# A change to a kernel

A Trainium2 kernel in raw Bass. Each change is traced through the code before it is run; then its result is given, and at the end why.

## The inputs

From the reference program:

~~~python
kernel_name = 'mk_cond_seq_d2_seqx_r8_66cf1c'
~~~

The reference program's inputs, by name, type and shape:

~~~text
x: float32 [32, 128, 128]
cond_256: float32 [32, 32]
fside_BxS_0: float32 [32, 128]
L0_cond_norm_w: float32 [128, 32]
L0_cond_up_w: float32 [1024, 128]
L0_cond_down_w: float32 [128, 512]
L1_cond_W_t1: float32 [128, 32]
L1_cond_b_t1: float32 [128]
L1_cond_W_t2: float32 [128, 128]
L1_cond_b_t2: float32 [128]
L1_cond_W_c: float32 [768, 128]
L1_cond_b_c: float32 [768]
L1_cond_W_qkv: float32 [384, 128]
L1_cond_b_qkv: float32 [384]
L1_cond_W_o: float32 [128, 128]
L1_cond_b_o: float32 [128]
L1_cond_W_f1: float32 [512, 128]
L1_cond_b_f1: float32 [512]
L1_cond_W_f2: float32 [128, 512]
L1_cond_b_f2: float32 [128]
~~~

## The kernel

This version passes the check below. Parts that the changes do not touch are left out, as marked.

~~~python
from contextlib import ExitStack
import numpy as np
import concourse.bass as bass
from concourse import mybir
F32 = mybir.dt.float32
BF16 = mybir.dt.bfloat16
ALU = mybir.AluOpType
ACT = mybir.ActivationFunctionType
X_AXIS = mybir.AxisListType.X
P = 128
B = 32
D = 128
C = 32
FF = 512
FC = FF // P
NH = 16
DH = D // NH
GRP = 4
GT = GRP * P
NG = B // GRP
NQ = 4
HQ = NH // NQ
VW = 32
Q_PART = [0, 0, 0, 1, 1, 2]
K_PART = [0, 1, 2, 0, 1, 0]
K_MAX = DH * len(Q_PART)
K_EXP = K_MAX + 3
BF16_ONES = float(np.array([0x3F803F80], np.uint32).view(np.float32)[0])
ROUND = 1.5 * 2.0 ** 23
EARLY = dict(up=2 * FF, down=FF, eye=P, scale_fside=B, b_t1=1, b_t2=1, t2=D)
LATE = dict(cw=6 * D, b_c=6, wq=D, wk=D, wv=D, wo=D, f1=FF, f2=FF, b_q=1, b_k=1, b_v=1, b_o=1,
            b_f1=FC, b_f2=1)
def columns(widths):
    at, out = 0, {}
    for name, w in widths.items():
        out[name] = (at, at + w)
        at += w
    return out, at
EARLY_AT, EARLY_W = columns(EARLY)
LATE_AT, LATE_W = columns(LATE)
class Count:
    def __init__(self, eng, i, width):
        self.eng, self.i, self.width, self.kept = eng, i, width, {}
        self.static = isinstance(i, int)
    def at(self, c, times=1, plus=0, now=False):
        by, add = self.width * times, c * times + plus
        if self.static:
            return by * self.i + add
        if (by, add) not in self.kept:
            self.kept[by, add] = self.eng.snap(self.i * by + add)
            if now:
                self.eng.to_reg(self.kept[by, add])
        return self.kept[by, add]
    def per(self, width):
        other = Count(self.eng, self.i, width)
        other.kept = self.kept
        return other
    def live(self, c, total):
        return not self.static or 0 <= self.width * self.i + c < total
def passes(eng, width, first, last, total, body):
    for i in range(first):
        body(Count(eng, i, width))
    with eng.Fori(first, last) as i:
        body(Count(eng, i, width))
    for i in range(last, total):
        body(Count(eng, i, width))
def build(nc, x, early, late, cond, out):
    x_d = x.rearrange("b t d -> t b d")
    out_d = out.rearrange("b t d -> t b d")
    with ExitStack() as ctx:
        def sb(name, shape, dt=F32):
            return ctx.enter_context(nc.sbuf_tensor(name, shape, dt))
        def sem(name):
            return ctx.enter_context(nc.semaphore(name))
        def sems(name, n):
            return [sem(f"{name}{k}") for k in range(n)]
# ... lines 77 to 80 left out
        def we(name):
            a, b = EARLY_AT[name]
            return w_early[:, a:b]
        def wl(name):
            a, b = LATE_AT[name]
            return w_late[:, a:b]
        eye = we("eye")
# ... lines 88 to 117 left out
        stats = sb("stats", [P, GRP, 6])
        mv = sb("mv", [P, GRP, 2])
        var_e = sb("var_e", [P, GRP])
        rstd = sb("rstd", [P, GRP])
        xc = sb("xc", [P, GRP, D])
        xn = sb("xn", [P, GRP, D])
        h1T = sb("h1T", [D, GRP, P])
        q_f = sb("q_f", [D, GT])
        k_f = sb("k_f", [D, GT])
        q_rest = sb("q_rest", [D, GT])
        k_rest = sb("k_rest", [D, GT])
        q_part = sb("q_part", [D, 3, GT], BF16)
        k_part = sb("k_part", [D, 3, GT], BF16)
        q_st = [sb(f"q_st{n}", [64, NH, GT], BF16) for n in range(2)]
        k_st = [sb(f"k_st{n}", [64, NH, GT], BF16) for n in range(2)]
        v_aug = sb("v_aug", [P, 2, GRP, NH, VW])
        mx = sb("mx", [P, 2, NH])
        m_rest = sb("m_rest", [P, NH])
# ... lines 136 to 139 left out
        o_inv = sb("o_inv", [P, NQ, HQ])
        o_tok = sb("o_tok", [P, NQ, HQ, DH])
        oT = sb("oT", [D, B * P])
        projT = sb("projT", [D, GRP, P])
# ... lines 144 to 146 left out
        psum = ctx.enter_context(nc.psum_tensor("psum", [P, 8, 512], F32))
        def bank(n):
            return psum[:, n, :]
        x_loaded, early_loaded, late_loaded, cond_loaded = sem("x_loaded"), sem("early_loaded"), sem("late_loaded"), sem("cond_loaded")
        const_set, half_set, eye_b_set, kv_const_set = sem("const_set"), sem("half_set"), sem("eye_b_set"), sem("kv_const_set")
        scale0_mm, scale0_set, t1_mm, t1_set, t2_mm, t2_set, c_set, mods_mm, mods_set = (
            sem(n) for n in ("scale0_mm", "scale0_set", "t1_mm", "t1_set", "t2_mm", "t2_set", "c_set", "mods_mm", "mods_set"))
        wabs_set, wabs_mm, wstep_set, winv_set, wrnd_set, wint_set, wtern_set, wternT_mm, wternT_set = (
            sem(n) for n in ("wabs_set", "wabs_mm", "wstep_set", "winv_set", "wrnd_set", "wint_set", "wtern_set", "wternT_mm", "wternT_set"))
        ssq_act, ssq_dve, ms_set, rstd0_set = sem("ssq_act"), sem("ssq_dve"), sem("ms_set"), sem("rstd0_set")
        a_xn, a_xT, a_h0T, a_gate_mm, a_val_mm, a_gate, a_hid, a_amax, a_qstep, a_qscale, a_ystep, a_hrnd, a_hint, a_hintT_mm, a_hintT, a_y_mm, a_x1 = (
            sem("a_" + n) for n in ("xn", "xT", "h0T", "gate_mm", "val_mm", "gate", "hid", "amax", "qstep", "qscale", "ystep", "hrnd", "hint", "hintT_mm", "hintT", "y_mm", "x1"))
        g_stats, g_mv, g_var, g_rstd, g_xc, g_xn, g_xT, g_h1T, g_q_mm, g_k_mm, g_v_mm, g_q, g_k, g_v, g_split = (
            sem("g_" + n) for n in ("stats", "mv", "var", "rstd", "xc", "xn", "xT", "h1T", "q_mm", "k_mm", "v_mm", "q", "k", "v", "split"))
        g_q_split, g_k_split, q_stacked, k_stacked = sem("g_q_split"), sem("g_k_split"), sem("q_stacked"), sem("k_stacked")
        b_s, b_max, b_s2, b_exp, b_av = (sems("b_" + n, NQ) for n in ("s", "max", "s2", "exp", "av"))
        b_m1, b_mrest, b_m2, b_m, b_mT_mm, b_mT, m_stacked, b_oraw, b_o4, b_oinv, b_otok, b_oT_mm, b_oT = (
            sem("b_" + n) for n in ("m1", "mrest", "m2", "m", "mT_mm", "mT", "m_stacked", "oraw", "o4", "oinv", "otok", "oT_mm", "oT"))
        c_proj_mm, c_proj, c_res_mm, c_x2, c_stats, c_mv, c_var, c_rstd, c_xc, c_xn, c_xT, c_h2T, c_f2_mm, c_yT, c_y_mm, c_out, stored = (
            sem("c_" + n) for n in ("proj_mm", "proj", "res_mm", "x2", "stats", "mv", "var", "rstd", "xc", "xn", "xT", "h2T", "f2_mm", "yT", "y_mm", "out", "stored"))
        c_f1_mm, c_gelu = sems("c_f1_mm", FC), sems("c_gelu", FC)
        block = ctx.enter_context(nc.Block())
        def mm(o, w, m, start=True, stop=True):
            return nc.tensor.matmul(o, w, m, start=start, stop=stop)
        def tile_cols(t, off, n=1):
            return t[:, off:off + n * D] if isinstance(off, int) else t[:, bass.ds(off, n * D)]
        def col(t, c):
            return t[:, c:c + 1] if isinstance(c, int) else t[:, bass.ds(c, 1)]
        @block.sync
        def _(sp):
            sp.dma_start(w_cond[:, :], cond).then_inc(cond_loaded, 16)
            for g in range(0, NG, 2):
                sp.dma_start(x_tok[:, g * GT:(g + 2) * GT], x_d[:, g * GRP:(g + 2) * GRP, :]).then_inc(x_loaded, 16)
            sp.dma_start(w_late[:, :], late).then_inc(late_loaded, 16)
            def stack_q(g, rows):
                for r in rows:
                    sp.dma_start(q_st[g % 2][DH * r:DH * r + DH, :, :], q_part[:, Q_PART[r], :]).then_inc(q_stacked, 16)
            def stack_k(g, rows):
                for r in rows:
                    sp.dma_start(k_st[g % 2][DH * r:DH * r + DH, :, :], k_part[:, K_PART[r], :]).then_inc(k_stacked, 16)
            def attention(t):
                two = t.per(2)
                for j in range(8):
                    b = j - 8
                    g = (j + 1) // 4 - 1
                    stacks = two.live(g, NG)
                    def send_max():
                        if t.live(b + 1, B):
                            n = (b + 1) % 8
                            transposed = t.at(b + 2, now=True)
                            sp.wait_ge(b_mT, transposed)
                            sp.dma_start(q_st[n // 4][K_MAX:K_EXP, :, (n % 4) * P:(n % 4 + 1) * P],
                                         m_T[:, n % 2, :]).then_inc(m_stacked, 16)
                    if j % 4 == 3:
                        send_max()
                        if stacks:
                            ready, exps_done = two.at(g + 1, now=True), t.at(b + 1, now=True)
                            sp.wait_ge(g_q, ready)
                            if two.live(g - 2, NG):
                                sp.wait_ge(b_s2[3], exps_done)
                            stack_q(g, [0, 1, 2])
                    elif j % 4 == 0:
                        if stacks:
                            ready = two.at(g + 1, now=True)
                            sp.wait_ge(g_q_split, ready)
                            stack_q(g, [3])
                        send_max()
                        if stacks:
                            stack_q(g, [4, 5])
                            sp.wait_ge(g_k, ready)
                            stack_k(g, [0, 3, 5])
                    elif j % 4 == 1:
                        if stacks:
                            ready = two.at(g + 1, now=True)
                            sp.wait_ge(g_k_split, ready)
                            stack_k(g, [1])
                        send_max()
                        if stacks:
                            stack_k(g, [4, 2])
                    else:
                        send_max()
            sp.wait_ge(kv_const_set, 4)
            passes(sp, 8, 2, 4, 5, attention)
            def store(t):
                if t.live(-3, NG):
                    g = t.at(-3, GRP, now=True)
                    sp.wait_ge(c_out, t.at(-2))
                    dst = out_d[:, g:g + GRP, :] if t.static else out_d[:, bass.ds(g, GRP), :]
                    sp.dma_start(dst, out_t[:, :, :]).then_inc(stored, 16)
            passes(sp, 1, 4, 8, NG + 3, store)
            sp.wait_ge(stored, 16 * NG)
        @block.tensor
        def _(pe):
            pe.wait_ge(cond_loaded, 16)
# ... lines 241 to 260 left out
            def gated_mlp(t):
                for j in range(4):
# ... lines 263 to 268 left out
                    if t.live(j, B):
                        pe.wait_ge(a_xn, t.at(j + 1))
                        if t.live(j - 1, B):
                            pe.wait_ge(a_h0T, t.at(j))
                        nc.tensor.transpose(bank(0)[:, 0:P], xn0[:, j % 2, :], eye).then_inc(a_xT, 1)
                    if t.live(j - 3, B):
                        n = (j - 3) % 2
# ... lines 276 to 297 left out
            def scores(c, q, sem_, k_rows, base):
                qs, ks, t0 = q_st[c // 4], k_st[c // 4], (c % 4) * P
                for h in range(HQ):
                    qh, kh = qs[0:k_rows, q * HQ + h, t0:t0 + P], ks[0:k_rows, q * HQ + h, t0:t0 + P]
                    w, m = (qh, kh) if k_rows == K_MAX else (kh, qh)
                    last = mm(bank(base + q % 2)[:, h * P:(h + 1) * P], w, m)
                last.then_inc(sem_, 1)
            def attention(t):
                two = t.per(2)
                for j in range(8):
                    b, pb = j - 8, j - 6
                    on, pre = t.live(b, B), t.live(pb, B)
                    g = j // 4
                    def exp_pass(q):
                        if not on:
                            return
                        if q == 0:
                            pe.wait_ge(m_stacked, t.at(b + 1, 16))
                        if q >= 2:
                            pe.wait_ge(b_exp[q - 2], t.at(b + 1))
                        if q == 1 and t.live(b - 2, B):
                            pe.wait_ge(b_oT, t.at(b - 1))
                        scores(b % 8, q, b_s2[q], K_EXP, 2)
                    def max_pass(q):
                        if not pre:
                            return
                        if q == 0 and j % 4 == 2:
                            pe.wait_ge(q_stacked, two.at(g, 16 * len(Q_PART)))
                            pe.wait_ge(k_stacked, two.at(g, 16 * len(K_PART)))
                        if q >= 2:
                            pe.wait_ge(b_max[q - 2], t.at(pb + 1))
                        elif t.live(pb - 1, B):
                            pe.wait_ge(b_max[q + 2], t.at(pb))
                        scores(pb % 8, q, b_s[q], K_MAX, 0)
                    def weigh(q):
                        if not on:
                            return
                        pe.wait_ge(b_exp[q], t.at(b + 1))
                        if q == 0 and j % 4 == 0:
                            pe.wait_ge(g_v, two.at(g - 1))
                        for r in range(HQ):
                            last = mm(bank(4)[VW * r:VW * (r + 1), q * P:(q + 1) * P],
                                      v_aug[:, g % 2, b % 4, q * HQ + r, :], probs[:, q, r, :])
                        last.then_inc(b_av[q], 1)
                    def to_tokens(c):
                        pe.wait_ge(b_oraw, t.at(c + 1))
                        for s in range(NQ):
                            last = nc.tensor.transpose(bank(5)[:, s * P:(s + 1) * P], o_raw[:, s, :], eye)
                        last.then_inc(b_o4, 1)
                    def to_features(c):
                        pe.wait_ge(b_otok, t.at(c + 1))
                        nc.tensor.transpose(bank(7)[:, 0:P], o_tok[:, :, :, :].rearrange("p a b c -> p (a b c)"), eye).then_inc(b_oT_mm, 1)
                    exp_pass(0)
                    exp_pass(1)
                    max_pass(0)
                    if t.live(b + 1, B):
                        pe.wait_ge(b_m, t.at(b + 2))
                    max_pass(1)
                    if t.live(b + 1, B):
                        nc.tensor.transpose(bank(7).bitcast(BF16)[0:3 * NH, 0:P],
                                            m_part[:, (b + 1) % 2, :, :].rearrange("p a h -> p (a h)"),
                                            eye_b[:, :]).then_inc(b_mT_mm, 1)
                    if t.live(b - 1, B):
                        to_tokens(b - 1)
                    exp_pass(2)
                    if j % 4 == 2 and two.live(g, NG):
                        pe.wait_ge(g_h1T, two.at(g + 1))
                        mm(bank(6), wl("wq"), h1T[:, :, :]).then_inc(g_q_mm, 1)
                    if j % 4 == 3 and two.live(g, NG):
                        pe.wait_ge(g_q, two.at(g + 1))
                        mm(bank(6), wl("wk"), h1T[:, :, :]).then_inc(g_k_mm, 1)
                    if j % 4 == 1 and two.live(g - 1, NG):
                        pe.wait_ge(g_k, two.at(g))
                        for s in range(GRP):
                            last = mm(bank(6)[:, s * D:(s + 1) * D], h1T[:, s, :], wl("wv"))
                        last.then_inc(g_v_mm, 1)
                    weigh(0)
                    max_pass(2)
                    exp_pass(3)
                    weigh(1)
                    max_pass(3)
                    if t.live(b - 1, B):
                        if t.live(b + 1, B):
                            pe.wait_ge(b_mT, t.at(b + 2))
                        to_features(b - 1)
                    weigh(2)
                    if j % 4 == 1 and two.live(g, NG):
                        pe.wait_ge(g_xn, two.at(g + 1))
                        if two.live(g - 1, NG):
                            pe.wait_ge(g_v, two.at(g))
                        for s in range(GRP):
                            last = nc.tensor.transpose(bank(6)[:, s * P:(s + 1) * P], xn[:, s, :], eye)
                        last.then_inc(g_xT, 1)
                    weigh(3)
                    if t.static and t.i == B // 8 and j == 7:
                        to_tokens(b)
                        pe.wait_ge(b_oT, t.at(b))
                        to_features(b)
            passes(pe, 8, 2, 4, 5, attention)
            pe.wait_ge(b_oT, B)
            def mlp(t):
                def up(f):
                    if t.live(-2, NG):
                        if f == 0:
                            pe.wait_ge(c_h2T, t.at(-1))
                        if f >= 2:
                            pe.wait_ge(c_gelu[f - 2], t.at(-1))
                        elif t.live(-3, NG):
                            pe.wait_ge(c_gelu[f + 2], t.at(-2))
                        mm(bank(2 + f % 2), wl("f1")[:, f * P:(f + 1) * P], h2T).then_inc(c_f1_mm[f], 1)
                h2T = h1T[:, :, :]
                if t.live(0, NG):
                    if t.live(-1, NG):
                        pe.wait_ge(c_proj, t.at(0))
                    mm(bank(0), wl("wo"), tile_cols(oT, t.at(0, GT), GRP)).then_inc(c_proj_mm, 1)
                up(0)
                up(1)
# ... lines 415 to 444 left out
        def _(act):
            act.dma_start(w_early[:, :], early).then_inc(early_loaded, 16)
            act.wait_ge(t1_mm, 1)
            act.wait_ge(early_loaded, 16)
            nc.scalar.activation(t1[:, :], bank(1)[:, 0:B], ACT.Silu, bias=we("b_t1")).then_inc(t1_set, 1)
            act.wait_ge(t2_set, 1)
            nc.scalar.activation(c_act[:, :], t2[:, :], ACT.Silu).then_inc(c_set, 1)
            act.wait_ge(x_loaded, 16 * (NG // 2))
            with act.Fori(0, B // 2) as i:
                nc.scalar.activation(tile_cols(oT, i * D), tile_cols(x_tok, i * D), ACT.Square,
                                     accum_out=col(ssq, i)).then_inc(ssq_act, 1)
            def gated_mlp(t):
                for j in range(4):
                    if t.live(j - 1, B):
                        n = (j - 1) % 2
                        act.wait_ge(a_gate_mm, t.at(j))
                        if t.live(j - 3, B):
                            act.wait_ge(a_hid, t.at(j - 2))
                        nc.scalar.activation(gate[:, n, :], bank(1 + n), ACT.Gelu).then_inc(a_gate, 1)
                    if t.live(j, B):
                        act.wait_ge(a_xT, t.at(j + 1))
                        if t.live(j - 2, B):
                            act.wait_ge(a_val_mm, t.at(j - 1))
                        nc.scalar.activation(h0T[:, j % 2, :], bank(0)[:, 0:P], ACT.Copy,
                                             scale=col(scale0, t.at(j))).then_inc(a_h0T, 1)
                    if t.live(j - 2, B):
                        n = (j - 2) % 2
                        act.wait_ge(a_qscale, t.at(j - 1))
                        if t.live(j - 4, B):
                            act.wait_ge(a_hint, t.at(j - 3))
                        nc.scalar.activation(hrnd[:, n, :], hid[:, n, :], ACT.Copy, bias=ROUND,
                                             scale=qscale[:, (j - 2) % 4:(j - 2) % 4 + 1]).then_inc(a_hrnd, 1)
            act.wait_ge(scale0_set, 1)
            passes(act, 4, 2, 8, 9, gated_mlp)
            act.wait_ge(late_loaded, 16)
            def attention(t):
                two = t.per(2)
                for j in range(8):
# ... lines 483 to 485 left out
                    def save_raw(c):
                        act.wait_ge(b_av[3], t.at(c + 1))
                        nc.scalar.copy(o_raw[:, :, :].rearrange("p a b -> p (a b)"), bank(4)).then_inc(b_oraw, 1)
                    def save_features(c):
                        act.wait_ge(b_oT_mm, t.at(c + 1))
                        nc.scalar.activation(tile_cols(oT, t.at(c, P)), bank(7)[:, 0:P], ACT.Identity,
                                             bias=wl("b_v")).then_inc(b_oT, 1)
                    def exps(q):
                        act.wait_ge(b_s2[q], t.at(b + 1))
                        nc.scalar.activation(probs[:, q, :, :].rearrange("p a b -> p (a b)"), bank(2 + q % 2), ACT.Exp,
                                             scale=DH ** -0.5).then_inc(b_exp[q], 1)
                    if t.live(b - 1, B):
                        save_raw(b - 1)
                    if on:
                        exps(0)
                    if t.live(b + 1, B):
                        act.wait_ge(b_mT_mm, t.at(b + 2))
                        nc.scalar.copy(m_T[:, (b + 1) % 2, :], bank(7).bitcast(BF16)[0:3 * NH, 0:P]).then_inc(b_mT, 1)
                    if on:
                        exps(1)
                        exps(2)
                    def project(name, mm_done, full, part, split, stacked, done):
                        act.wait_ge(mm_done, two.at(g + 1))
                        if two.live(g - 1, NG):
                            act.wait_ge(split, two.at(g))
                            act.wait_ge(stacked, two.at(g, 16 * 6))
                        nc.scalar.activation(full[:, :], bank(6), ACT.Identity, bias=wl(name))
                        nc.scalar.activation(part[:, 0, :], bank(6), ACT.Identity, bias=wl(name)).then_inc(done, 1)
                    if j % 4 == 3 and two.live(g, NG):
                        project("b_k", g_k_mm, k_f, k_part, g_k_split, k_stacked, g_k)
                    if on:
                        exps(3)
                    if t.live(b - 1, B):
                        save_features(b - 1)
                    if j % 4 == 1 and two.live(g, NG):
                        act.wait_ge(g_xT, two.at(g + 1))
                        if t.static and t.i == 0 and j == 1:
                            act.wait_ge(mods_set, 6)
                        for s in range(GRP):
                            last = nc.scalar.activation(h1T[:, s, :], bank(6)[:, s * P:(s + 1) * P], ACT.Identity,
                                                        bias=col(mods[:, 1, :], t.at(4 * g + s)), scale=col(mods[:, 0, :], t.at(4 * g + s)))
                        last.then_inc(g_h1T, 1)
                    if j % 4 == 2 and two.live(g, NG):
                        project("b_q", g_q_mm, q_f, q_part, g_q_split, q_stacked, g_q)
                    if t.static and t.i == B // 8 and j == 7:
                        save_raw(b)
                        save_features(b)
            passes(act, 8, 2, 4, 5, attention)
            def mlp(t):
                if t.live(-2, NG):
                    for f in range(FC):
                        act.wait_ge(c_f1_mm[f], t.at(-1))
                        if f == 0 and t.live(-3, NG):
                            act.wait_ge(c_f2_mm, t.at(-2))
                        nc.scalar.activation(g_act[:, f, :], bank(2 + f % 2), ACT.Gelu_apprx_tanh,
                                             bias=wl("b_f1")[:, f:f + 1]).then_inc(c_gelu[f], 1)
            passes(act, 1, 4, 8, NG + 3, mlp)
        @block.vector
        def _(dve):
# ... lines 545 to 550 left out
            dve.wait_ge(early_loaded, 16)
            v.tensor_copy(eye_b[:, :], eye).then_inc(eye_b_set, 1)
            v.tensor_reduce(w_abs[:, :], we("down"), X_AXIS, ALU.add, apply_absolute_value=True).then_inc(wabs_set, 1)
            dve.wait_ge(scale0_mm, 1)
            v.tensor_scalar(scale0[:, :], bank(0)[:, 0:B], 1.0, None, ALU.add).then_inc(scale0_set, 1)
            dve.wait_ge(wabs_mm, 1)
            v.tensor_scalar(w_step[:, :], bank(2)[:, 0:1], 1.0 / (D * FF), 1e-5, ALU.mult, ALU.max).then_inc(wstep_set, 1)
            dve.wait_ge(wstep_set, 1)
            v.reciprocal(w_inv[:, :], w_step[:, :]).then_inc(winv_set, 1)
            dve.wait_ge(winv_set, 1)
            v.tensor_scalar(w_rnd[:, :], we("down"), w_inv[:, :], ROUND, ALU.mult, ALU.add).then_inc(wrnd_set, 1)
            dve.wait_ge(wrnd_set, 1)
            v.tensor_scalar(w_int[:, :], w_rnd[:, :], -ROUND, 1.0, ALU.add, ALU.min).then_inc(wint_set, 1)
            dve.wait_ge(wint_set, 1)
            v.tensor_scalar(w_tern[:, :], w_int[:, :], -1.0, None, ALU.max).then_inc(wtern_set, 1)
            dve.wait_ge(t2_mm, 1)
            v.scalar_tensor_tensor(t2[:, :], bank(3)[:, 0:B], we("b_t2"), we("scale_fside"), ALU.add, ALU.add).then_inc(t2_set, 1)
            dve.wait_ge(wternT_mm, 1)
            v.tensor_copy(w_ternT[:, :, :].rearrange("p a b -> p (a b)"), bank(4).bitcast(BF16)[:, 0:FF]).then_inc(wternT_set, 1)
            dve.wait_ge(x_loaded, 16 * (NG // 2))
            for b in range(B // 2, B):
                v.tensor_tensor_reduce(tile_cols(oT, b * D), tile_cols(x_tok, b * D), tile_cols(x_tok, b * D), 1.0, 0.0,
                                       ALU.mult, ALU.add, col(ssq, b)).then_inc(ssq_dve, 1)
            dve.wait_ge(ssq_dve, B // 2)
            dve.wait_ge(ssq_act, B // 2)
            v.tensor_scalar(ms[:, :], ssq[:, :], 1.0 / D, 1e-6, ALU.mult, ALU.add).then_inc(ms_set, 1)
            dve.wait_ge(mods_mm, 1)
            dve.wait_ge(late_loaded, 16)
            for n in range(6):
                v.tensor_scalar(mods[:, n, :], bank(5)[:, n * B:(n + 1) * B], wl("b_c")[:, n:n + 1], None, ALU.add).then_inc(mods_set, 1)
            def gated_mlp(t):
                for j in range(4):
# ... lines 583 to 597 left out
                    if t.live(j - 4, B):
# ... lines 599 to 601 left out
                        dve.wait_ge(a_ystep, t.at(j - 3))
                        v.scalar_tensor_tensor(xs, bank(6)[:, 0:D], ystep[:, m:m + 1], xs, ALU.mult, ALU.add).then_inc(a_x1, 1)
                    if t.live(j - 1, B):
                        m = (j - 1) % 4
# ... lines 606 to 608 left out
                        v.reciprocal(qscale[:, m:m + 1], qstep[:, m:m + 1]).then_inc(a_qscale, 1)
                        v.tensor_scalar(ystep[:, m:m + 1], qstep[:, m:m + 1], w_step[:, :], None, ALU.mult).then_inc(a_ystep, 1)
            passes(dve, 4, 2, 8, 9, gated_mlp)
            dve.wait_ge(a_x1, B)
            def attention(t):
                two = t.per(2)
                for j in range(8):
# ... lines 616 to 618 left out
                    def maxima(q):
                        if pre:
                            dve.wait_ge(b_s[q], t.at(pb + 1))
                            v.tensor_reduce(mx[:, pb % 2, q * HQ:(q + 1) * HQ], bank(q % 2).rearrange("p (h k) -> p h k", h=HQ),
                                            X_AXIS, ALU.max).then_inc(b_max[q], 1)
                    def normalize(c):
                        heads = bank(5).rearrange("p (q r c) -> p q r c", q=NQ, c=VW)
                        dve.wait_ge(b_o4, t.at(c + 1))
                        v.reciprocal(o_inv[:, :, :], heads[:, :, :, DH]).then_inc(b_oinv, 1)
                        dve.wait_ge(b_oinv, t.at(c + 1))
                        v.tensor_tensor(o_tok[:, :, :, :].rearrange("p q r c -> p (q r) c"),
                                        bank(5).rearrange("p (h c) -> p h c", c=VW)[:, :, 0:DH],
                                        o_inv[:, :, :].rearrange("p q r -> p (q r)").unsqueeze(2).to_broadcast([P, NH, DH]),
                                        ALU.mult).then_inc(b_otok, 1)
                    maxima(0)
                    maxima(1)
                    if t.live(b - 1, B):
                        normalize(b - 1)
                    if j % 4 == 0 and two.live(g, NG):
                        if two.live(g - 1, NG):
                            dve.wait_ge(g_xn, two.at(g))
                        for s in range(GRP):
                            v.bn_stats(stats[:, s, :], tile_cols(x_tok, t.at(j + s, D)))
                        v.drain()
                        for s in range(GRP):
                            last = v.bn_aggr(mv[:, s, :], stats[:, s, :])
                        last.then_inc(g_mv, 1)
                    if j % 4 == 1 and two.live(g - 1, NG):
                        dve.wait_ge(g_v_mm, two.at(g))
                        if t.static and t.i == 0:
                            dve.wait_ge(kv_const_set, 4)
                        v.tensor_copy(v_aug[:, (g - 1) % 2, :, :, 0:DH].rearrange("p s h d -> p (s h) d"),
                                      bank(6).rearrange("p (sh d) -> p sh d", d=DH)).then_inc(g_v, 1)
                    maxima(2)
                    maxima(3)
                    if pre:
                        m, parts = mx[:, pb % 2, :], m_part[:, pb % 2, :, :]
                        dve.wait_ge(b_max[3], t.at(pb + 1))
                        v.tensor_scalar(parts[:, 0, :], m, -1.0, None, ALU.mult).then_inc(b_m1, 1)
                        dve.wait_ge(b_m1, t.at(pb + 1))
                        v.scalar_tensor_tensor(m_rest[:, :], m, -1.0, parts[:, 0, :], ALU.mult, ALU.subtract).then_inc(b_mrest, 1)
                        dve.wait_ge(b_mrest, t.at(pb + 1))
                        v.tensor_copy(parts[:, 1, :], m_rest[:, :]).then_inc(b_m2, 1)
                        dve.wait_ge(b_m2, t.at(pb + 1))
                        v.tensor_tensor(parts[:, 2, :], m_rest[:, :], parts[:, 1, :], ALU.subtract).then_inc(b_m, 1)
                    if t.static and t.i == B // 8 and j == 7:
                        normalize(b)
            passes(dve, 8, 2, 4, 5, attention)
            def mlp(t):
                bo, bf2 = wl("b_o"), wl("b_f2")
                if t.live(0, NG):
                    dve.wait_ge(c_proj_mm, t.at(1))
                    for s in range(GRP):
                        last = v.tensor_scalar(projT[:, s, :], bank(0)[:, s * P:(s + 1) * P], bo,
                                               col(mods[:, 4, :], t.at(0, GRP, s)), ALU.add, ALU.mult)
                    last.then_inc(c_proj, 1)
                    xs = tile_cols(x_tok, t.at(0, GT), GRP)
                    dve.wait_ge(c_res_mm, t.at(1))
                    if t.live(-1, NG):
                        dve.wait_ge(c_xn, t.at(0))
                    v.tensor_tensor(xs, bank(1), xs, ALU.add).then_inc(c_x2, 1)
                    v.drain()
                    for s in range(GRP):
                        v.bn_stats(stats[:, s, :], tile_cols(x_tok, t.at(0, GT, s * D)))
                    v.drain()
                    for s in range(GRP):
                        last = v.bn_aggr(mv[:, s, :], stats[:, s, :])
                    last.then_inc(c_mv, 1)
                if t.live(-1, NG):
                    dve.wait_ge(c_xT, t.at(0))
                    for s in range(GRP):
                        last = v.tensor_scalar(h1T[:, s, :], bank(4)[:, s * P:(s + 1) * P],
                                               col(mods[:, 2, :], t.at(-1, GRP, s)), col(mods[:, 3, :], t.at(-1, GRP, s)),
                                               ALU.mult, ALU.add)
                    last.then_inc(c_h2T, 1)
                if t.live(-3, NG):
# ... lines 695 to 697 left out
                    v.tensor_tensor(out_t[:, :, :].rearrange("p a b -> p (a b)"), bank(6),
                                    tile_cols(x_tok, t.at(-3, GT), GRP), ALU.add).then_inc(c_out, 1)
                if t.live(-2, NG):
                    dve.wait_ge(c_f2_mm, t.at(-1))
# ... lines 702 to 707 left out
        def _(pool):
            p = nc.gpsimd
            for n in range(2):
                p.memset(k_st[n][32:64, :, :].rearrange("p h t -> p (h t)").bitcast(F32), BF16_ONES).then_inc(kv_const_set, 1)
                pool.wait_ge(kv_const_set, n + 1)
            p.memset(v_aug[:, :, :, :, :].rearrange("p n s h c -> p (n s h c)"), 0.0).then_inc(kv_const_set, 1)
            pool.wait_ge(kv_const_set, 3)
            p.memset(v_aug[:, :, :, :, DH:DH + 1].rearrange("p n s h c -> p (n s h) c"), 1.0).then_inc(kv_const_set, 1)
            pool.wait_ge(half_set, 4)
            pool.wait_ge(ms_set, 1)
            p.tensor_tensor(rstd0[:, :], ms[:, :], half[:, :], ALU.pow).then_inc(rstd0_set, 1)
            pool.wait_ge(rstd0_set, 1)
            def gated_mlp(t):
                for j in range(4):
                    if t.live(j, B):
                        if t.live(j - 2, B):
                            pool.wait_ge(a_xT, t.at(j - 1))
                        p.tensor_tensor(xn0[:, j % 2, :], tile_cols(x_tok, t.at(j, D)),
                                        col(rstd0, t.at(j)).to_broadcast([P, D]), ALU.mult).then_inc(a_xn, 1)
                    if t.live(j - 2, B):
                        n = (j - 2) % 2
                        pool.wait_ge(a_hrnd, t.at(j - 1))
                        if t.live(j - 4, B):
                            pool.wait_ge(a_hintT_mm, t.at(j - 3))
                        p.tensor_tensor(hint[:, n, :], hrnd[:, n, :], round_c[:, :].to_broadcast([P, FF]), ALU.subtract).then_inc(a_hint, 1)
            passes(pool, 4, 2, 8, 9, gated_mlp)
            def normalize(t, off, mv_set, var_set, rstd_set, xc_set, xn_set, n):
                p.tensor_tensor(var_e[:, :], mv[:, :, 1], eps_c[:, :].to_broadcast([P, GRP]), ALU.add).then_inc(var_set, 1)
                p.tensor_tensor(xc[:, :, :], tile_cols(x_tok, off, GRP).rearrange("p (s d) -> p s d", s=GRP),
                                mv[:, :, 0].unsqueeze(2).to_broadcast([P, GRP, D]), ALU.subtract).then_inc(xc_set, 1)
                pool.wait_ge(var_set, n)
                p.tensor_tensor(rstd[:, :], var_e[:, :], half[:, 0:GRP], ALU.pow).then_inc(rstd_set, 1)
                pool.wait_ge(rstd_set, n)
                pool.wait_ge(xc_set, n)
                p.tensor_tensor(xn[:, :, :], xc[:, :, :], rstd[:, :].unsqueeze(2).to_broadcast([P, GRP, D]), ALU.mult).then_inc(xn_set, 1)
            def attention(t):
                two = t.per(2)
                for j in range(8):
                    g = j // 4
                    if j % 4 == 0 and two.live(g, NG):
                        pool.wait_ge(g_mv, two.at(g + 1))
                        if two.live(g - 1, NG):
                            pool.wait_ge(g_xT, two.at(g))
                        normalize(t, two.at(g, GT), g_mv, g_var, g_rstd, g_xc, g_xn, two.at(g + 1))
                    if j % 4 == 3 and two.live(g, NG):
                        for full, part, rest, ready, done in ((q_f, q_part, q_rest, g_q, g_q_split), (k_f, k_part, k_rest, g_k, g_k_split)):
                            pool.wait_ge(ready, two.at(g + 1))
                            p.tensor_tensor(rest[:, :], full[:, :], part[:, 0, :], ALU.subtract).then_inc(g_split, 1)
                            k = 4 if full is k_f else 2
                            pool.wait_ge(g_split, two.at(g, 4, k - 1))
                            p.tensor_tensor(part[:, 1, :], rest[:, :], zero_c[:, :].to_broadcast([P, GT]), ALU.add).then_inc(g_split, 1)
                            pool.wait_ge(g_split, two.at(g, 4, k))
                            p.tensor_tensor(part[:, 2, :], rest[:, :], part[:, 1, :], ALU.subtract).then_inc(done, 1)
            passes(pool, 8, 2, 4, 5, attention)
            def mlp(t):
                if t.live(0, NG):
                    pool.wait_ge(c_mv, t.at(1))
                    if t.live(-1, NG):
                        pool.wait_ge(c_xT, t.at(0))
                    normalize(t, t.at(0, GT), c_mv, c_var, c_rstd, c_xc, c_xn, t.at(1))
            passes(pool, 1, 4, 8, NG + 3, mlp)
def kernel(**inputs):
    import concourse.bacc as bacc
    from concourse.bass_utils import run_bass_kernel_spmd
    a = {k: np.asarray(v) for k, v in inputs.items()}
    W = lambda n: a["L1_cond_" + n]
    by_dim = lambda m: m.reshape(NH, DH, -1).transpose(1, 0, 2).reshape(D, -1)
    cols = lambda v, n=1: v.reshape(n, P).T
    wq, wk, wv = W("W_qkv").reshape(3, D, D)
    bq, bk, bv = W("b_qkv").reshape(3, D)
    f2 = W("W_f2").T.reshape(FC, P, D).transpose(1, 0, 2).reshape(P, FF)
    early = np.concatenate([a["L0_cond_up_w"].T, a["L0_cond_down_w"], np.eye(P, dtype=np.float32), a["fside_BxS_0"].T,
                            cols(W("b_t1")), cols(W("b_t2")), W("W_t2").T], axis=1)
    late = np.concatenate([W("W_c").T, cols(W("b_c"), 6), by_dim(wq).T, by_dim(wk).T, wv.T, W("W_o").T, W("W_f1").T, f2,
# ... lines 782 to 786 left out
    args = [nc.dram_tensor(n, v.shape, mybir.dt.from_np(v.dtype), kind="ExternalInput").ap() for n, v in arrays.items()]
    out = nc.dram_tensor("out", (B, P, D), F32, kind="ExternalOutput").ap()
# ... lines 789 to 792 left out
~~~

## The check

Each version is built for the chip and then run in the instruction-level simulator with its race detector on. The run must end, and the outputs must be finite and agree with the reference within bounds. A version can fail by a data race, a semaphore race, a deadlock, NaN or inf, wrong values, a read of memory that it has not written, or a refusal by the build. The simulator fills memory that was never written with NaN and refuses most reads of bytes that still belong to an earlier tile.

## Change 1, to the kernel above

~~~diff
--- before.py
+++ after.py
@@ -156,8 +156,8 @@
         ssq_act, ssq_dve, ms_set, rstd0_set = sem("ssq_act"), sem("ssq_dve"), sem("ms_set"), sem("rstd0_set")
         a_xn, a_xT, a_h0T, a_gate_mm, a_val_mm, a_gate, a_hid, a_amax, a_qstep, a_qscale, a_ystep, a_hrnd, a_hint, a_hintT_mm, a_hintT, a_y_mm, a_x1 = (
             sem("a_" + n) for n in ("xn", "xT", "h0T", "gate_mm", "val_mm", "gate", "hid", "amax", "qstep", "qscale", "ystep", "hrnd", "hint", "hintT_mm", "hintT", "y_mm", "x1"))
-        g_stats, g_mv, g_var, g_rstd, g_xc, g_xn, g_xT, g_h1T, g_q_mm, g_k_mm, g_v_mm, g_q, g_k, g_v, g_split = (
-            sem("g_" + n) for n in ("stats", "mv", "var", "rstd", "xc", "xn", "xT", "h1T", "q_mm", "k_mm", "v_mm", "q", "k", "v", "split"))
+        g_stats, g_mv, g_var, g_rstd, g_xc, g_xn, g_xT, g_h1T, g_q_mm, g_k_mm, g_v_mm, g_q, g_k, g_q0, g_k0, g_v, g_split = (
+            sem("g_" + n) for n in ("stats", "mv", "var", "rstd", "xc", "xn", "xT", "h1T", "q_mm", "k_mm", "v_mm", "q", "k", "q0", "k0", "v", "split"))
         g_q_split, g_k_split, q_stacked, k_stacked = sem("g_q_split"), sem("g_k_split"), sem("q_stacked"), sem("k_stacked")
         b_s, b_max, b_s2, b_exp, b_av = (sems("b_" + n, NQ) for n in ("s", "max", "s2", "exp", "av"))
         b_m1, b_mrest, b_m2, b_m, b_mT_mm, b_mT, m_stacked, b_oraw, b_o4, b_oinv, b_otok, b_oT_mm, b_oT = (
@@ -201,7 +201,7 @@
                         send_max()
                         if stacks:
                             ready, exps_done = two.at(g + 1, now=True), t.at(b + 1, now=True)
-                            sp.wait_ge(g_q, ready)
+                            sp.wait_ge(g_q0, ready)
                             if two.live(g - 2, NG):
                                 sp.wait_ge(b_s2[3], exps_done)
                             stack_q(g, [0, 1, 2])
@@ -213,7 +213,7 @@
                         send_max()
                         if stacks:
                             stack_q(g, [4, 5])
-                            sp.wait_ge(g_k, ready)
+                            sp.wait_ge(g_k0, ready)
                             stack_k(g, [0, 3, 5])
                     elif j % 4 == 1:
                         if stacks:
@@ -350,28 +350,37 @@
                     exp_pass(0)
                     exp_pass(1)
                     max_pass(0)
+                    max_pass(1)
+                    if t.live(b - 1, B):
+                        to_tokens(b - 1)
                     if t.live(b + 1, B):
                         pe.wait_ge(b_m, t.at(b + 2))
-                    max_pass(1)
+                    exp_pass(2)
                     if t.live(b + 1, B):
                         nc.tensor.transpose(bank(7).bitcast(BF16)[0:3 * NH, 0:P],
                                             m_part[:, (b + 1) % 2, :, :].rearrange("p a h -> p (a h)"),
                                             eye_b[:, :]).then_inc(b_mT_mm, 1)
-                    if t.live(b - 1, B):
-                        to_tokens(b - 1)
-                    exp_pass(2)
                     if j % 4 == 2 and two.live(g, NG):
                         pe.wait_ge(g_h1T, two.at(g + 1))
                         mm(bank(6), wl("wq"), h1T[:, :, :]).then_inc(g_q_mm, 1)
                     if j % 4 == 3 and two.live(g, NG):
                         pe.wait_ge(g_q, two.at(g + 1))
+                        pe.wait_ge(g_q0, two.at(g + 1))
                         mm(bank(6), wl("wk"), h1T[:, :, :]).then_inc(g_k_mm, 1)
-                    if j % 4 == 1 and two.live(g - 1, NG):
+                    if j % 4 == 0 and two.live(g - 1, NG):
                         pe.wait_ge(g_k, two.at(g))
+                        pe.wait_ge(g_k0, two.at(g))
                         for s in range(GRP):
                             last = mm(bank(6)[:, s * D:(s + 1) * D], h1T[:, s, :], wl("wv"))
                         last.then_inc(g_v_mm, 1)
                     weigh(0)
+                    if j % 4 == 1 and two.live(g, NG):
+                        pe.wait_ge(g_xn, two.at(g + 1))
+                        if two.live(g - 1, NG):
+                            pe.wait_ge(g_v, two.at(g))
+                        for s in range(GRP):
+                            last = nc.tensor.transpose(bank(6)[:, s * P:(s + 1) * P], xn[:, s, :], eye)
+                        last.then_inc(g_xT, 1)
                     max_pass(2)
                     exp_pass(3)
                     weigh(1)
@@ -381,13 +390,6 @@
                             pe.wait_ge(b_mT, t.at(b + 2))
                         to_features(b - 1)
                     weigh(2)
-                    if j % 4 == 1 and two.live(g, NG):
-                        pe.wait_ge(g_xn, two.at(g + 1))
-                        if two.live(g - 1, NG):
-                            pe.wait_ge(g_v, two.at(g))
-                        for s in range(GRP):
-                            last = nc.tensor.transpose(bank(6)[:, s * P:(s + 1) * P], xn[:, s, :], eye)
-                        last.then_inc(g_xT, 1)
                     weigh(3)
                     if t.static and t.i == B // 8 and j == 7:
                         to_tokens(b)
@@ -504,15 +506,17 @@
                     if on:
                         exps(1)
                         exps(2)
-                    def project(name, mm_done, full, part, split, stacked, done):
-                        act.wait_ge(mm_done, two.at(g + 1))
+                    if j % 4 == 3 and two.live(g, NG):
+                        act.wait_ge(g_k_mm, two.at(g + 1))
                         if two.live(g - 1, NG):
-                            act.wait_ge(split, two.at(g))
-                            act.wait_ge(stacked, two.at(g, 16 * 6))
-                        nc.scalar.activation(full[:, :], bank(6), ACT.Identity, bias=wl(name))
-                        nc.scalar.activation(part[:, 0, :], bank(6), ACT.Identity, bias=wl(name)).then_inc(done, 1)
-                    if j % 4 == 3 and two.live(g, NG):
-                        project("b_k", g_k_mm, k_f, k_part, g_k_split, k_stacked, g_k)
+                            act.wait_ge(g_k_split, two.at(g))
+                        nc.scalar.activation(k_f[:, :], bank(6), ACT.Identity, bias=wl("b_k")).then_inc(g_k, 1)
+                    if j % 4 == 0 and two.live(g - 1, NG):
+                        act.wait_ge(g_v_mm, two.at(g))
+                        if t.static and t.i == 0:
+                            act.wait_ge(kv_const_set, 4)
+                        nc.scalar.copy(v_aug[:, (g - 1) % 2, :, :, 0:DH].rearrange("p s h d -> p (s h) d"),
+                                       bank(6).rearrange("p (sh d) -> p sh d", d=DH)).then_inc(g_v, 1)
                     if on:
                         exps(3)
                     if t.live(b - 1, B):
@@ -526,7 +530,10 @@
                                                         bias=col(mods[:, 1, :], t.at(4 * g + s)), scale=col(mods[:, 0, :], t.at(4 * g + s)))
                         last.then_inc(g_h1T, 1)
                     if j % 4 == 2 and two.live(g, NG):
-                        project("b_q", g_q_mm, q_f, q_part, g_q_split, q_stacked, g_q)
+                        act.wait_ge(g_q_mm, two.at(g + 1))
+                        if two.live(g - 1, NG):
+                            act.wait_ge(g_q_split, two.at(g))
+                        nc.scalar.activation(q_f[:, :], bank(6), ACT.Identity, bias=wl("b_q")).then_inc(g_q, 1)
                     if t.static and t.i == B // 8 and j == 7:
                         save_raw(b)
                         save_features(b)
@@ -643,13 +650,16 @@
                         for s in range(GRP):
                             last = v.bn_aggr(mv[:, s, :], stats[:, s, :])
                         last.then_inc(g_mv, 1)
-                    if j % 4 == 1 and two.live(g - 1, NG):
-                        dve.wait_ge(g_v_mm, two.at(g))
-                        if t.static and t.i == 0:
-                            dve.wait_ge(kv_const_set, 4)
-                        v.tensor_copy(v_aug[:, (g - 1) % 2, :, :, 0:DH].rearrange("p s h d -> p (s h) d"),
-                                      bank(6).rearrange("p (sh d) -> p sh d", d=DH)).then_inc(g_v, 1)
                     maxima(2)
+                    for step, bias, mm_done, part, split, stacked, done in (
+                            (2, "b_q", g_q_mm, q_part, g_q_split, q_stacked, g_q0),
+                            (3, "b_k", g_k_mm, k_part, g_k_split, k_stacked, g_k0)):
+                        if j % 4 == step and two.live(g, NG):
+                            dve.wait_ge(mm_done, two.at(g + 1))
+                            if two.live(g - 1, NG):
+                                dve.wait_ge(split, two.at(g))
+                                dve.wait_ge(stacked, two.at(g, 16 * 6))
+                            v.tensor_scalar(part[:, 0, :], bank(6), wl(bias), None, ALU.add).then_inc(done, 1)
                     maxima(3)
                     if pre:
                         m, parts = mx[:, pb % 2, :], m_part[:, pb % 2, :, :]
@@ -750,8 +760,9 @@
                             pool.wait_ge(g_xT, two.at(g))
                         normalize(t, two.at(g, GT), g_mv, g_var, g_rstd, g_xc, g_xn, two.at(g + 1))
                     if j % 4 == 3 and two.live(g, NG):
-                        for full, part, rest, ready, done in ((q_f, q_part, q_rest, g_q, g_q_split), (k_f, k_part, k_rest, g_k, g_k_split)):
+                        for full, part, rest, ready, ready0, done in ((q_f, q_part, q_rest, g_q, g_q0, g_q_split), (k_f, k_part, k_rest, g_k, g_k0, g_k_split)):
                             pool.wait_ge(ready, two.at(g + 1))
+                            pool.wait_ge(ready0, two.at(g + 1))
                             p.tensor_tensor(rest[:, :], full[:, :], part[:, 0, :], ALU.subtract).then_inc(g_split, 1)
                             k = 4 if full is k_f else 2
                             pool.wait_ge(g_split, two.at(g, 4, k - 1))
~~~

### Trace

1. The diff, hunk by hunk.
 - Semaphores `g_q0`, `g_k0` are added; 17 names meet 17 strings in the same order.
 - SP: `stack_q(g, [0, 1, 2])` waits `g_q0`, and `stack_k(g, [0, 3, 5])` waits `g_k0`.
 - PE: `max_pass(1)`, `to_tokens` and `exp_pass(2)` move ahead of the `m_part` transpose (banks 0/1, 5, 2, 7). The V matmul moves from j%4==1 to j%4==0 (bank 6). The xn transposes move from after `weigh(2)` to after `weigh(0)`. The K and V matmuls get extra waits.
 - ACT: writes only `q_f`, `k_f`, and now `v_aug` from bank 6.
 - DVE: loses the `v_aug` copy and gains `part[:, 0, :]` from bank 6.
 - Pool: also waits `ready0`.

2. Bank 6, one group. For i=1, g=0 (group 2):
 - j=1: the transposes wait `g_xn`>=3 and `g_v`>=2.
 - j=2: the Q matmul waits `g_h1T`>=3, which ACT raises after its last read of the transposes.
 - j=3: the K matmul waits `g_q`>=3 and `g_q0`>=3, so both readers of Q are finished.
 - j=4 (g=1): the V matmul waits `g_k`>=3 and `g_k0`>=3.
 - j=5: the transposes wait `g_v`>=3.

 Every PE write follows all reads. At i=0, V of group 0 comes at j=4. The last is i=4, j=0, `two.live(-1, 8)` giving group 7, with `g_k`>=8; at j=4 group 8 is not live. Eight V results are made.

3. `h1T`: V reads it at j=4, and ACT rewrites it at j=5 behind `g_xT`, raised by PE matmuls issued after V. The Trainium skill states that matmuls start and complete in program order, so this overwrite is ordered.

4. `v_aug` slots. At i=1, j=0 ACT writes slot (-1)%2=1 with group 1; at j=4 it writes slot 0 with group 2. Does `weigh` still read the old contents? Slot 1 is read at j=4..7 of the previous trip and slot 0 at j=0..3. ACT waits `g_v_mm`, raised by a V matmul behind those `weigh` matmuls. In the other direction, `weigh(0)` at i=1, j=0 waits `g_v`>=1 (group 0) and at j=4 `g_v`>=2 (group 1, made at j=0). Each read has its write.

5. The removed DVE block took `g_v_mm` and `kv_const_set` with it. ACT takes both over. The static i=0 case first occurs at j=4, before any ACT write to `v_aug`, and it waits `kv_const_set`>=4, after the zeros and the ones column. Columns 0:DH are written; the ones at DH remain. The ACT copy reads PSUM as [128, 64, 8] and writes SBUF fp32, which its ports allow.

6. `q_part[:, 0, :]` and `q_f`. DVE waits `g_q_mm`, then `g_q_split` for the previous group and `q_stacked`>=96 times groups. The Pool reads and all six DMAs of the previous group are over. ACT's `q_f` waits `g_q_split`; no DMA reads `q_f`, so dropping the stacked wait there is covered. Pool waits both `g_q` and `g_q0` before the subtract. SP reads part 0 after `g_q0`, parts 1 and 2 after `g_q_split`. K is the same. DVE's bias `wl("b_q")` has passed `late_loaded`, and the [P,1] fp32 scalar is legal. Both results are q+b in fp32; any last-bit difference goes into `rest`, so the three parts still add up to `q_f`.

7. Bank 6 read by ACT and DVE together: after `g_q_mm`, ACT's `q_f` and DVE's `part[:, 0, :]` have nothing between them, and likewise for K. Is this a race? The bytes are only read, so no ordering hazard in the data exists. The Trainium skill nevertheless says that on silicon two different engines on one bank and quadrant collide, read against read included. Overlap is possible: at j=3 ACT reads after `exps(2)`, DVE after `maxima(2)`. Whether the check's race detector counts two reads as a conflict is not shown by any printed line. This suspicion remains open.

8. The moved PE block. `max_pass(1)` has its own `b_max[3]` wait for bank 1. `to_tokens(b-1)` waits `b_oraw`; bank 5 was released by the `b_otok` wait in the preceding `to_features`. `exp_pass(2)` waits `b_exp[0]`. The transpose into bank 7 still follows `b_m` and, through `exp_pass(1)`, `b_oT`>=b-1, meaning batch b-2 is out. `to_features` waits `b_mT` before overwriting bank 7. For `m_part`, DVE rewrites a slot one iteration after the transpose, behind later `b_s` increments. For bank 4, `to_tokens` still precedes `weigh(0)`, so the raw copy is out.

9. Can the new order deadlock? ACT at j does exps 0, m_T copy, exps 1, 2, then `k_f` or V, exps 3.
 - PE reaches the m transpose needing only `b_exp[0]`, `b_oraw` and `b_m` from DVE's preceding iteration.
 - At j=0 PE waits `g_k` (ACT, j=3) and `g_k0` (DVE, j=3 after `maxima(2)`). DVE there needs `max_pass(2)` of j=3, already issued, and `k_stacked` of the earlier group, sent by SP at j=4/5 of that group.
 - At j=0 ACT's V copy needs `g_v_mm`, issued before `weigh(0)`; exps 2 before it needs only `exp_pass(2)`.
 - At j=1 the transposes now precede `max_pass(2)`. `g_xn` comes from Pool after `g_mv`, which DVE raises at j=0 before `maxima(2)`. Pool's earlier split needs j=2 and j=3 results only.
 - At j=2 DVE's `g_q_mm` is issued before `max_pass(2)`. The last `q_stacked` DMAs of the previous group are sent by SP at its j=0, needing `b_mT` of that j.

 No wait points back to a later instruction of its own chain.

10. SP stacks and slots. `k_st` reuse still rests on `b_s2[3]`: at i=2, j=3 SP waits `b_s2[3]`>=12, batch 11, the last of group 2, before group 4 overwrites slot 0. `stack_k` comes later on SP. `ready` is set in the same branch. `g_q0` and `g_k0` each have one producer, DVE, raised by 1, so their thresholds 1..8 are unambiguous.

11. Registers: DVE adds `two.at(g+1)` and two multiples for `stacked`, a handful beside those kept. The builder's limit is not printed. The partly omitted parts of `attention` hold definitions such as `on` and `pre` that the diff leaves alone.

12. Weighing: hangs, stale tiles and value changes are closed by steps 2 to 10. The riskiest new access is DVE's read of bank 6 beside ACT's. It is read against read, and the `g_q0`/`g_k0` waits on PE close the following write. Should the detector flag two readers of one bank, the failure would be a bank conflict. Forecast: a pass is likelier, with that conflict as the main alternative.

Verdict before the run: it passes the check (chance of passing: 69 in 100).

### Result

The version failed with a data race.

~~~text
PsumBankConflict: PSUM bank conflict (core 0): Activation READ(psum) and the earlier DVE READ(psum) both use PSUM bank 6, partitions 0-31, and nothing orders them: the earlier instruction is DVE instruction #287 and engine Activation is only synchronized with DVE instructions through #286.
Prior Instruction I-3734 : DVE TensorScalarPtr wait:S[g_q_mm]>=1 out=[dt.bfloat16@q_part_set:[[1536, 128], [1, 512]]] in=[dt.float32@psum_set+3072:[[4096, 128], [1, 512]], dt.float32@w_late_set+2310:[[2319, 128], [1, 1]]] op0=AluOpType.add reverse0=False op1=AluOpType.bypass reverse1=False apply_transpose=False is_tensor_scalar_addr=False is_scalar_tensor_tensor=False is_tensor_tensor_scan=False negate_second_output=False  update:S[g_q0]++1
Current Instruction I-2783 : ACT Activation wait:S[g_q_mm]>=1 out=[dt.float32@q_f_set:[[512, 128], [1, 512]]] in=[dt.float32@psum_set+3072:[[4096, 128], [1, 512]], dt.float32@w_late_set+2310:[[2319, 128], [1, 1]], 1, 0] func=ActivationFunctionType.Identity  update:S[g_q]++1
~~~

## Trying a fix

Step 7 found this fault: Activation `I-2783` and DVE `I-3734`, both released by `g_q_mm`, read bank 6 unordered. The K pair has it too. A repair must order each pair; ACT waiting for `g_q0` and `g_k0` keeps both moved copies on DVE.

~~~diff
--- before.py
+++ after.py
@@ -509,4 +509,5 @@
                     if j % 4 == 3 and two.live(g, NG):
                         act.wait_ge(g_k_mm, two.at(g + 1))
+                        act.wait_ge(g_k0, two.at(g + 1))
                         if two.live(g - 1, NG):
                             act.wait_ge(g_k_split, two.at(g))
@@ -532,4 +533,5 @@
                     if j % 4 == 2 and two.live(g, NG):
                         act.wait_ge(g_q_mm, two.at(g + 1))
+                        act.wait_ge(g_q0, two.at(g + 1))
                         if two.live(g - 1, NG):
                             act.wait_ge(g_q_split, two.at(g))
~~~

DVE raises each semaphore when its bank 6 read completes, so ACT reads afterwards. The new risk is a deadlock at j=3, where ACT waits before `exps(3)`. DVE there needs only `max_pass(2)`, which PE issues before `exp_pass(3)` and after waits that `exps(0)` satisfies. At j=2 ACT has already finished its exponentials. Counts match at one increment per group. A second fault hidden by the early stop remains possible, but a pass is likely. Chance of passing: 88 in 100.

The patched version passed the check.

The pass bears out ordering ACT's read after DVE's, and the patch cures the fault. It gives up their overlap, and it also puts ACT's read behind what DVE waits for first, the `q_stacked` and `k_stacked` waits included. The K wait was not tested alone, and the patched version was not run on a chip. "A repair must order each pair" is too strong: taking one reader off the bank also works. "DVE there needs only `max_pass(2)`" is false: it also waits `g_k_mm`, `g_k_split` and `k_stacked`, and before them `b_o4` and `b_oinv` in `normalize`. The words "after waits that `exps(0)` satisfies" are false too: before `max_pass(2)` at j=3 PE also waits, among others, `m_stacked`, `b_oT`, `b_max`, `b_oraw`, `b_m`, `g_q` and `g_q0`. None of these needs the `k_f` read or the `exps(3)` of that same j, so the new wait closes no cycle.

## Why change 1 failed

The rule comes from the PSUM page of the Trainium skill: two engines on one bank and quadrant collide, reads against reads included. Before the change, `project` issued both reads on ACT, in one queue. A chip would be harmed whenever the two reads overlap: the page measured ScalarE-read with VectorE-read raising `PSUM_COLLISION` and mostly returning wrong data.

The trace in hindsight. Step 7 found the exact pair and recalled that reads collide, then left the suspicion open, and step 12 forecast a pass. Step 7 argued: "The bytes are only read, so no ordering hazard in the data exists." That holds for data dependences but does not make the pair safe on a chip, and the run shows that the check counts two readers of one bank.

The code showed the missing order. ACT's `act.wait_ge(g_q_mm, two.at(g + 1))` and DVE's `dve.wait_ge(mm_done, two.at(g + 1))` name the same semaphore for Q, and neither engine waits on the other's `g_q` or `g_q0` before its read. The PE waits credited in step 12 order only the following write.

Step 9 is also loose: PE reaches the `m_part` transpose after more than `b_exp[0]`, `b_oraw` and `b_m`, since `exp_pass(0)` waits `m_stacked`, `exp_pass(1)` waits `b_oT`, and `max_pass` waits `b_max`. Step 1 is wrong that `max_pass(1)` moves ahead of the `m_part` transpose: it already stood before that transpose, and moves only ahead of the `b_m` wait and of nothing else. Its ACT line also leaves out `h1T`, which ACT writes from bank 6 too.

To carry over. When a second reader of a PSUM bank moves from one engine to another, look for something that orders the two reads themselves, either a direct wait or a chain of waits through other engines. A shared producer semaphore does not order them, and ScalarE and VectorE reads of one bank and quadrant collide when they overlap.
